# Relation-message sum moved from identity matmuls on the TensorEngine to reductions on the VectorEngine in the per-tile slot groups

A Trainium2 kernel in raw Bass, reviewed for correctness before it was run.

## The reference

~~~python
import numpy as np
import jax
import jax.numpy as jnp
def _softmax(x, axis=-1):
    return jax.nn.softmax(x, axis=axis)
def _gelu(x):
    return jax.nn.gelu(x, approximate=True)
def _silu(x):
    return jax.nn.silu(x)
def _sigmoid(x):
    return jax.nn.sigmoid(x)
def _layernorm(x, axis=-1, eps=1e-05):
    m = jnp.mean(x, axis=axis, keepdims=True)
    v = jnp.var(x, axis=axis, keepdims=True)
    return (x - m) / jnp.sqrt(v + eps)
def _scatter_add(tgt, idx, src, axis=0):
    return tgt.at[idx].add(src)
def _segment_sum(src, seg, n):
    return jax.ops.segment_sum(src, seg, n)
kernel_name = 'mk_gnn_resnorm_d1_gnn_r32_787cc8'
def setup_inputs(seed: int=0):
    np.random.seed(seed)
    _w = jnp.asarray
    def _rec_inputs():
        import jax
        import jax.numpy as jnp
        _gk = jax.random.key(seed)
        x = -0.0004942 + 1 * jax.random.normal(jax.random.fold_in(_gk, 1), (3125, 128), jnp.float32)
        _s = jax.random.randint(jax.random.fold_in(_gk, 2), (50000,), 0, 3125, jnp.int32)
        _d = jax.random.randint(jax.random.fold_in(_gk, 3), (50000,), 0, 3125, jnp.int32)
        _loop = jnp.arange(3125, dtype=jnp.int32)
        src = jnp.concatenate([_s, _d, _loop])
        dst = jnp.concatenate([_d, _s, _loop])
        _o = jnp.argsort(dst, stable=True)
        src = src[_o]
        dst = dst[_o]
        edge_type_16 = jax.random.randint(jax.random.fold_in(_gk, 12), (103125,), 0, 16, jnp.int32)
        edge_weight = jax.random.uniform(jax.random.fold_in(_gk, 13), (103125,), jnp.float32, 0.0, 0.999998)
        return (x, src, dst, edge_type_16, edge_weight)
    x, src, dst, edge_type_16, edge_weight = _rec_inputs()
    def _L0_gnn_setup():
        import jax, jax.numpy as jnp
        import numpy as np
        N, E, D, R, H, L = (30000, 15000, 128, 16, 4, 3)
        DH = D // H
        key = jax.random.key(seed)
        ks = jax.random.split(key, 16)
        s = 1.0 / np.sqrt(D)
        return {'feat': jax.random.normal(ks[0], (N, D), jnp.float32), 'src': jax.random.randint(ks[1], (E,), 0, N, jnp.int32), 'dst': jax.random.randint(ks[2], (E,), 0, N, jnp.int32), 'etype': jax.random.randint(ks[3], (E,), 0, R, jnp.int32), 'temporal_weight': jax.random.uniform(ks[4], (E,), jnp.float32), 'W_rel': jax.random.normal(ks[5], (L, R, D, D), jnp.float32) * s, 'b_rel': jnp.zeros((L, D), jnp.float32), 'W_loop': jax.random.normal(ks[6], (L, D, D), jnp.float32) * s, 'W_gat': jax.random.normal(ks[7], (L, D, D), jnp.float32) * s, 'attn_l': jax.random.normal(ks[8], (L, H, DH), jnp.float32) * s, 'attn_r': jax.random.normal(ks[9], (L, H, DH), jnp.float32) * s, 'b_gat': jnp.zeros((L, D), jnp.float32), 'W_fuse': jax.random.normal(ks[10], (2 * D, D), jnp.float32) * (1.0 / np.sqrt(2 * D)), 'b_fuse': jnp.zeros((D,), jnp.float32), 'W_gate': jax.random.normal(ks[11], (D + 1, D), jnp.float32) * s, 'b_gate': jnp.zeros((D,), jnp.float32)}
    _L0_gnn_all = _L0_gnn_setup()
    _L0_gnn_in = {k: v for k, v in _L0_gnn_all.items() if k in ('W_rel', 'b_rel', 'W_loop', 'W_gat', 'attn_l', 'attn_r', 'b_gat', 'W_fuse', 'b_fuse', 'W_gate', 'b_gate')}
    del _L0_gnn_all
    return {'x': x, 'src': src, 'dst': dst, 'edge_type_16': edge_type_16, 'edge_weight': edge_weight, 'L0_gnn_W_rel': _L0_gnn_in['W_rel'], 'L0_gnn_b_rel': _L0_gnn_in['b_rel'], 'L0_gnn_W_loop': _L0_gnn_in['W_loop'], 'L0_gnn_W_gat': _L0_gnn_in['W_gat'], 'L0_gnn_attn_l': _L0_gnn_in['attn_l'], 'L0_gnn_attn_r': _L0_gnn_in['attn_r'], 'L0_gnn_b_gat': _L0_gnn_in['b_gat'], 'L0_gnn_W_fuse': _L0_gnn_in['W_fuse'], 'L0_gnn_b_fuse': _L0_gnn_in['b_fuse'], 'L0_gnn_W_gate': _L0_gnn_in['W_gate'], 'L0_gnn_b_gate': _L0_gnn_in['b_gate']}
def reference(x, src, dst, edge_type_16, edge_weight, L0_gnn_W_rel, L0_gnn_b_rel, L0_gnn_W_loop, L0_gnn_W_gat, L0_gnn_attn_l, L0_gnn_attn_r, L0_gnn_b_gat, L0_gnn_W_fuse, L0_gnn_b_fuse, L0_gnn_W_gate, L0_gnn_b_gate):
    import jax
    import jax.numpy as jnp
    def _L0_gnn_ref(feat, src, dst, etype, temporal_weight, W_rel, b_rel, W_loop, W_gat, attn_l, attn_r, b_gat, W_fuse, b_fuse, W_gate, b_gate):
        import jax, jax.numpy as jnp
        import numpy as np
        N, E, D, R, H, L = (30000, 15000, 128, 16, 4, 3)
        DH = D // H
        n = feat.shape[0]
        h = feat
        tw_mean = jnp.mean(temporal_weight)
        for l in range(L):
            ht = jnp.einsum('nd,rdo->nro', h, W_rel[l])
            msg = ht[src, etype]
            h_rel = jax.ops.segment_sum(msg, dst, num_segments=n)
            h_rel = h_rel + h @ W_loop[l] + b_rel[l]
            z = (h @ W_gat[l]).reshape(n, H, DH)
            el = jnp.sum(z * attn_l[l], axis=-1)
            er = jnp.sum(z * attn_r[l], axis=-1)
            e = jax.nn.leaky_relu(el[src] + er[dst], 0.2)
            m = jax.ops.segment_max(e, dst, num_segments=n)
            ex = jnp.exp(e - m[dst])
            denom = jax.ops.segment_sum(ex, dst, num_segments=n)
            alpha = ex / denom[dst]
            h_gat = jax.ops.segment_sum(alpha[:, :, None] * z[src], dst, num_segments=n)
            h_gat = h_gat.reshape(n, D) + b_gat[l]
            hc = jnp.concatenate([h_rel, h_gat], axis=1) @ W_fuse + b_fuse
            if l == 0:
                avg = jnp.full((n, 1), tw_mean, dtype=hc.dtype)
                gate = jax.nn.sigmoid(jnp.concatenate([hc, avg], axis=1) @ W_gate + b_gate)
                hc = hc * gate
            h = jax.nn.relu(hc)
        return h
    x = _layernorm(x + _L0_gnn_ref(x, src, dst, edge_type_16, edge_weight, L0_gnn_W_rel, L0_gnn_b_rel, L0_gnn_W_loop, L0_gnn_W_gat, L0_gnn_attn_l, L0_gnn_attn_r, L0_gnn_b_gat, L0_gnn_W_fuse, L0_gnn_b_fuse, L0_gnn_W_gate, L0_gnn_b_gate), axis=-1)
    return x
_drawn_inputs = setup_inputs
def setup_inputs(seed=0):
    import zlib
    import numpy as np
    out = dict(_drawn_inputs(seed))
    spreads = {'L0_gnn_b_rel': (0.0, 0.302),
     'L0_gnn_b_gat': (0.0, 0.327),
     'L0_gnn_b_fuse': (0.0, 0.1),
     'L0_gnn_b_gate': (0.0, 0.497)}
    factors = {'L0_gnn_attn_r': 2.929}
    for name, (base, spread) in spreads.items():
        noise = np.random.default_rng([zlib.crc32(name.encode()), seed]).standard_normal(out[name].shape)
        drawn = base * np.exp(spread * noise) if base else spread * noise
        out[name] = jnp.asarray(drawn.astype(out[name].dtype))
    for name, factor in factors.items():
        out[name] = (out[name] * factor).astype(out[name].dtype)
    return out
~~~

## The kernel before

This version passed the check below.

Parts that the change does not touch are left out, as marked.

~~~python
from contextlib import ExitStack
import concourse.bass as bass
from concourse import mybir
ALU = mybir.AluOpType
ACT = mybir.ActivationFunctionType
AX = mybir.AxisListType
F32 = mybir.dt.float32
BF16 = mybir.dt.bfloat16
I32 = mybir.dt.int32
U32 = mybir.dt.uint32
P = 128
PAIR = 16
BLOCK = 64
ELL = BLOCK + PAIR
NEG = -1.0e30
LEAST = -1.0e37
SLOPE = 0.2
EPS = 1e-5
def gnn_kernel(nc, x, src, dst, etype, eweight, W_rel, b_rel, W_loop, W_gat, attn_l, attn_r, b_gat,
               W_fuse, b_fuse, W_gate, b_gate, out):
    N, D = x.shape
    E = src.shape[0]
    L, R = W_rel.shape[0], W_rel.shape[1]
    H, DH = attn_l.shape[1], attn_l.shape[2]
    assert D == P and H * DH == D
    T = -(-N // P)
    NP_ = T * P
    EP = 125
    EC = E // EP
    assert EP * EC == E
    ROW = 2 * D + H
    NULL = NP_ * R
    EX = DH + 1
    M_START, M_CNT, M_ID, M_ER = 0, 1, 2, 4
    M_LOOP = M_ER + H
    M_X = M_LOOP + D
    META = M_X + D
    ZW = D + H + H + D
    HB = 25
    assert EC % (3 * HB) == 0 and T % 2 == 1
    RC = R // 4
    assert RC * D == 512
    LOWER_BY = 16 * BLOCK // 2
    LO = 64
    HI = NP_ // LO
    CLS = P
    CONSTS = 17
    ROUNDS = EC // (3 * HB)
    ER_AHEAD = T - 2 * ROUNDS
    assert ER_AHEAD == 3 and ROUNDS % 2 == 1 and T > ROUNDS + 8
    assert HI == 2 * T and T <= HB
    with ExitStack() as ctx:
        def sb(name, shape, dt=F32):
            return ctx.enter_context(nc.sbuf_tensor(name, shape, dt))
        def ps(name, shape):
            return ctx.enter_context(nc.psum_tensor(name, shape, F32))
        def sem(name):
            return ctx.enter_context(nc.semaphore(name))
        def dram(name, shape, dt=F32):
            return nc.dram_tensor(name, shape, dt).ap()
# ... lines 61 to 114 left out
        HUB = T + 1
# ... lines 116 to 127 left out
        PAIRS = (HB + 1) // 2
        W = PAIRS * LO + HI * HB // 2
# ... lines 130 to 151 left out
        GROUPS = dict(A=8, B=8, t8=8, t7=7)
        PIECES = dict(t4=4, t2=2, t1=1)
        GA = ("A", "B", "t8", *PIECES)
        GK = dict(GROUPS, **PIECES)
        TAIL = GA[2:]
        room = meta_nat[:].rearrange("p t f -> p (t f)")
        slots, used = {}, 0
        slots["t8"] = scratch[:, 0:8 * ROW].rearrange("p (k f) -> p k f", k=8)
        for b in ("A", "B", "t7"):
            slots[b] = room[:, used:used + GK[b] * ROW].rearrange("p (k f) -> p k f", k=GK[b])
            used += GK[b] * ROW
        for b, first in zip(PIECES, (0, 4, 6)):
            slots[b] = slots["t7"][:, first:first + GK[b]]
        assert used <= T * META and 8 * ROW <= 3 * W
        stage_head = sb("stage_head", [P, PAIR], U32)
        stage_mid = {b: sb(f"stage_mid_{b}", [P, 8], U32) for b in "AB"}
        stage_tail = {b: sb(f"stage_{b}", [P, GK[b]], U32) for b in TAIL}
        stage_hub = {b: sb(f"stage_hub_{b}", [P, GK[b]], U32) for b in GA}
        stage_id = [sb(f"stage_id{i}", [P, 1], U32) for i in range(2)]
        blk_start = sb("blk_start", [P, 1])
        blk_left = sb("blk_left", [P, 1])
        blk_start_u = sb("blk_start_u", [P, 1], U32)
        blk_f = sb("blk_f", [P, 2, ELL])
        er_cur = sb("er_cur", [P, 1, H])
        raw = sb("raw", [P, 9, H])
        leaky = sb("leaky", [P, 9, H])
        top = sb("top", [P, 1, H])
        peak = sb("peak", [P, 1, H])
        logit = sb("logit", [P, 9, H])
        zx = sb("zx", [P, 9, H, EX])
        acc = sb("acc", [P, H, EX])
        rden = sb("rden", [P, H, 1])
        hg = sb("hg", [P, H, DH])
        hr = sb("hr", [P, D])
        hrT = sb("hrT", [P, P])
        hgT = sb("hgT", [P, P])
        hc = sb("hc", [P, P])
        th = sb("th", [P, P])
        y = sb("y", [P, D])
        yo = [sb(f"yo{i}", [P, D]) for i in range(2)]
        stats = sb("stats", [P, 6])
        mv = sb("mv", [P, 2])
        ve = sb("ve", [P, 1])
        nv = sb("newton", [P, 2])
        nv_i = sb("newton_i", [P, 1], I32)
        ps_rel = ps("ps_rel", [P, 512])
        ps_gat = ps("ps_gat", [P, 512])
        ps_mix = ps("ps_mix", [P, 512])
        ps_z = ps("ps_z", [P, 512])
        ps_tab = [ps(f"ps_tab{i}", [P, 512]) for i in range(2)]
        ps_cnt = ps("ps_cnt", [P, 512])
        ps_xT = [ps_rel[:, 0:P]] * 2 + [ps_mix[:, 0:P]] * 2
        mix = [ps_mix[:, 128 * i:128 * i + 128] for i in range(4)]
        wgt = ps_cnt[:, 0:9 * H].rearrange("p (k h o) -> p k h o", h=H, o=1)
        s_const = sem("const_ready")
        s_wload = sem("weights_loaded")
        s_wrload = sem("first_relation_weights_loaded")
        s_bload = sem("biases_loaded")
        s_dload = sem("dst_loaded")
        s_eload = sem("edges_loaded")
        s_ewload = sem("edge_weights_loaded")
        s_xload = sem("x_loaded_to_meta")
        s_xin = [sem(f"xin{i}_loaded") for i in range(4)]
        s_xin_used = [sem(f"xin{i}_used") for i in range(4)]
        s_xT_ps = sem("xT_in_psum")
        s_hT = [sem(f"hT{i}_ready") for i in range(4)]
        s_er_ps = sem("er_product_ready")
        s_er = sem("er_and_loop_of_natural_tile_ready")
        s_z_ps = sem("z_product_ready")
# ... lines 221 to 268 left out
        s_mid = {b: sem(f"next_{b}_staged") for b in "AB"}
        s_tail = sem("tail_staged")
        s_staged = sem("hub_indices_staged")
        s_blk = sem("block_step")
        s_landed = {b: sem(f"slots_{b}_landed") for b in GA[:2]}
        s_blk_ld = sem("block_fetched")
        s_landed |= {b: sem(f"slots_{b}_landed") for b in GA[2:]}
        s_lowered = sem("landed_counts_lowered")
        s_free = {b: sem(f"slots_{b}_free") for b in GROUPS}
        s_tile = sem("tile_started")
        s_raw = sem("raw_logits_ready")
        s_top = sem("running_top_ready")
        s_leaky = sem("leaky_ready")
        s_peak = sem("peak_ready")
        s_keep = sem("top_kept")
        s_logit = sem("logits_ready")
        s_wgt = sem("weights_ready")
        s_wcol = sem("weight_columns_ready")
        s_zx = sem("weighted_z_ready")
        s_scaled = sem("sums_rescaled")
        s_gat = sem("group_sum_ready")
        s_acc = sem("sums_updated")
        s_rden = sem("denominators_inverted")
        s_h2 = sem("node_sums_ready")
        s_T_ps = sem("node_sums_transposed")
        s_T = sem("transposed_sums_ready")
        s_fuse = sem("fused_in_psum")
        s_hc = sem("fused_ready")
        s_gate_ps = sem("gate_in_psum")
        s_th = sem("gate_ready")
        s_id = sem("ids_staged")
        s_norm = sem("norm_step")
# ... lines 301 to 307 left out
        def counter(eng, name, value):
            reg = eng.alloc_register(name)
            eng.reg_mov(reg, value)
            return reg
        def pair_loops(eng, first, pairs, in_first, n_lowered, n_land, pair):
            with eng.If(in_first > first):
                with eng.Fori(first, in_first):
# ... lines 315 to 333 left out
        def load_slots(eng, t):
# ... lines 335 to 339 left out
            return n, eng.snap(pairs, min_val=1, max_val=E // PAIR), eng.snap(in_first, min_val=1, max_val=BLOCK // PAIR)
        def tail_groups(eng, n, group):
            for b, mask in (("t8", 8), ("t7", 7)):
                has = counter(eng, f"has_{nc.next_id()}", 0)
                eng.reg_alu(has, n, mask, ALU.bitwise_and)
                with eng.If(eng.snap(has, min_val=0, max_val=mask) > 0):
                    group(b)
        def pieces(eng, n, run):
            for b, K in PIECES.items():
                has = counter(eng, f"has_{nc.next_id()}", 0)
# ... lines 350 to 354 left out
        def _(sp):
# ... lines 356 to 379 left out
            def load_tile(t, k):
# ... lines 381 to 384 left out
                else:
                    sp.dma_start(xin[k][:], x[bass.ds(t * P, P), :]).then_inc(s_xin[k], 16)
            def save_rows(t, k):
                to = table[0][bass.ds(t * (P * R), P * R), :].rearrange("(p r) f -> p (r f)", r=R)
# ... lines 389 to 422 left out
            sp.dma_start(meta_nat[:, 0:T - 1, M_X:META], x[0:(T - 1) * P, :].rearrange("(t p) d -> p t d", p=P)
                         ).then_inc(s_xload, 16)
            sp.dma_start(meta_nat[0:N - (T - 1) * P, T - 1, M_X:META], x[(T - 1) * P:N, :]).then_inc(s_xload, 16)
            for i in range(ROUNDS - 3, ROUNDS):
                round_(i, i % 2)
# ... lines 428 to 433 left out
        def _(pool):
# ... lines 435 to 454 left out
            g.memset(null_row[:, 0:2 * D], 0.0).then_inc(s_const, 1)
            g.memset(null_row[:, 2 * D:ROW], NEG).then_inc(s_const, 1)
            g.iota(meta_nat[:, :, M_ID], [[P, T]], base=0, channel_multiplier=1,
                   allow_small_or_imprecise_dtypes=True).then_inc(s_const, 1)
# ... lines 459 to 470 left out
            with pool.If(bad > 0):
# ... lines 472 to 482 left out
                with pool.Fori(0, EC) as c:
                    at = c * EP
                    pool.dma_start(sort_key[:], edge_cells[bass.ds(at, EP), :].bitcast(U32)).then_inc(s_sort_ld, 16)
                    pool.dma_start(sort_val[:], edge_rows_raw[bass.ds(at, EP), :]).then_inc(s_sort_ld, 16)
                    pool.dma_start(sort_keys[:], edge_cells[bass.ds(at, EP), :].bitcast(U32).rearrange("c o -> o c")
                                   .to_broadcast([EP, EP])).then_inc(s_sort_ld, 16)
# ... lines 489 to 515 left out
            by_rank = meta_ranked[:].rearrange("(t p) f -> p t f", p=P)
            pool.dma_start(meta[:, :, 0:M_ER], by_rank[:, :, 0:M_ER]).then_inc(s_meta_head, 16)
            pool.dma_start(meta[:, :, M_ER:META], by_rank[:, :, M_ER:META]).then_inc(s_meta, 16)
            pool.wait_ge(s_meta_cols, 3)
            for t in range(T):
                pool.indirect_dma_start(
                    out=ell[:, t, :], out_offset=None, in_=edge_rows[:],
                    in_offset=bass.IndirectOffsetOnAxis(ap=start_u[:, t:t + 1], axis=0)).then_inc(s_ell, 16)
            pool.wait_ge(s_slots_col, 1)
            pool.dma_start(tile_slots_dram[:], tile_slots_col[:]).then_inc(s_slots_saved, 16)
# ... lines 526 to 544 left out
            def gather(l, b, indices):
                for k in range(GK[b]):
                    pool.indirect_dma_start(
                        out=slots[b][:, k, :], out_offset=None, in_=table[l % 2],
                        in_offset=bass.IndirectOffsetOnAxis(ap=indices[:, k:k + 1], axis=0)
                    ).then_inc(s_landed[b], 16)
            def gather_hub(l, b):
                K = GK[b]
                pool.reg_add(at_now, at, 0)
                here = pool.snap(at_now, min_val=0, max_val=(HUB + 1) * ELL - K)
                g.tensor_copy(stage_hub[b][:].bitcast(I32), ell_flat[:, bass.ds(here, K)]).then_inc(s_staged, 1)
                pool.reg_add(at, at, K)
                pool.wait_ge(s_staged, n_staged)
                pool.reg_add(n_staged, n_staged, 1)
                gather(l, b, stage_hub[b])
            def next_block(t, first):
                def done():
                    pool.wait_ge(s_blk, n_blk)
                    pool.reg_add(n_blk, n_blk, 1)
                with pool.If(first):
                    g.tensor_copy(blk_start[:], meta[:, bass.ds(t, 1), M_START]).then_inc(s_blk, 1)
                    done()
                    g.tensor_copy(blk_left[:], meta[:, bass.ds(t, 1), M_CNT]).then_inc(s_blk, 1)
                    done()
                g.tensor_scalar(blk_start[:], blk_start[:], float(BLOCK), float(E), ALU.add, ALU.min
                                ).then_inc(s_blk, 1)
                done()
                g.tensor_scalar(blk_left[:], blk_left[:], -float(BLOCK), None, ALU.add).then_inc(s_blk, 1)
                done()
                g.tensor_copy(blk_start_u[:], blk_start[:]).then_inc(s_blk, 1)
                done()
                pool.indirect_dma_start(
                    out=ell[:, HUB, :], out_offset=None, in_=edge_rows[:],
                    in_offset=bass.IndirectOffsetOnAxis(ap=blk_start_u[:], axis=0)).then_inc(s_blk_ld, 16)
                pool.wait_ge(s_blk_ld, 16)
                pool.wait_ge(s_free["A"], n_free["A"])
# ... lines 581 to 586 left out
                done()
                g.tensor_scalar(blk_f[:, 1], ell[:, HUB, :], -float(NULL), None, ALU.add).then_inc(s_blk, 1)
                done()
                g.tensor_tensor(blk_f[:, 0], blk_f[:, 0], blk_f[:, 1], ALU.mult).then_inc(s_blk, 1)
                done()
                g.tensor_scalar(ell[:, HUB, :], blk_f[:, 0], float(NULL), None, ALU.add).then_inc(s_blk, 1)
                done()
            def store_tile(l, last):
# ... lines 595 to 597 left out
                else:
                    pool.wait_ge(s_yo, T if last else n_yo)
                    pool.reg_add(n_yo, n_yo, 1)
                pool.wait_ge(s_id, n_epi)
# ... lines 602 to 615 left out
            def tile(l, t):
# ... lines 617 to 635 left out
                with pool.If(pairs > BLOCK // PAIR):
# ... lines 637 to 641 left out
                    with pool.Fori(0, pool.snap(blocks, min_val=1, max_val=E // BLOCK)) as b:
# ... lines 643 to 646 left out
                        with pool.Fori(0, pool.snap(now, min_val=1, max_val=BLOCK // PAIR)):
                            for b in ("A", "B"):
                                free(b)
                                gather_hub(l, b)
                pool.wait_ge(s_tail, n_tail)
                pool.reg_add(n_tail, n_tail, 1)
                for is_hub, run in ((pairs > BLOCK // PAIR, lambda b: gather_hub(l, b)),
# ... lines 654 to 672 left out
        def _(act):
# ... lines 674 to 738 left out
            n_e = counter(act, "act_epi", 1)
            def group(K):
                act.wait_ge(s_logit, n_g)
                s.activation(wgt[:, 8 - K:9, :, 0], logit[:, 8 - K:9, :], ACT.Exp).then_inc(s_wgt, 1)
                s.activation(zx[:, 8 - K:8, :, DH], logit[:, 8 - K:8, :], ACT.Exp).then_inc(s_wcol, 1)
# ... lines 744 to 812 left out
        def _(pe):
            n_tab = counter(pe, "pe_tab", 1)
            def z_product(l, k, width):
                pe.wait_ge(s_rows, n_tab)
                pe.matmul(ps_z[:, 0:width], hT[k][:], wz[:, l, 0:width], start=True, stop=True).then_inc(s_z_ps, 1)
            def table_products(l, k, hT_count, width=ZW, mid=None, chunks=range(4)):
                if chunks[0] == 0:
                    pe.wait_ge(s_hT[k], hT_count)
# ... lines 821 to 838 left out
            def transpose_x(k):
                pe.wait_ge(s_xin[k], n_xin[k])
                pe.reg_add(n_xin[k], n_xin[k], 16)
                pe.transpose(ps_xT[k], xin[k][:], ident[:]).then_inc(s_xT_ps, 1)
            def transposed_x(k):
                pe.wait_ge(s_hT[k], n_hT[k])
# ... lines 845 to 891 left out
            pe.matmul(hist, zeros_bf[0:EP, 0:2 * LO], zeros_bf[0:EP, 0:2 * HI], start=False, stop=True,
                      skip_group_check=True).then_inc(s_hist, 1)
            pe.wait_ge(s_cnt, 1)
            halves = counts[:].rearrange("p (t o) c -> p c o t", o=2)
            pe.matmul(ps_rel[:, 0:T], lo_to_node[0][0][:], halves[:, 0, 0], start=True, stop=False)
            pe.matmul(ps_rel[:, 0:T], lo_to_node[1][0][:], halves[:, 1, 0], start=False, stop=False)
            pe.matmul(ps_rel[:, 0:T], lo_to_node[0][1][:], halves[:, 0, 1], start=False, stop=False)
            pe.matmul(ps_rel[:, 0:T], lo_to_node[1][1][:], halves[:, 1, 1], start=False, stop=True).then_inc(s_deg_nat, 1)
            pe.wait_ge(s_cls, 1)
            pe.wait_ge(s_er, T + 1)
# ... lines 902 to 917 left out
            for c in range(-(-T // 4)):
# ... lines 919 to 923 left out
                pe.matmul(place, upper_bf[:], oh_cls[:, :, tiles[0]:tiles[-1] + 1].rearrange("p v t -> p t v"),
                          start=True, stop=False, skip_group_check=True)
                pe.matmul(place, ones[:], diag[c % 2][:, 0:len(tiles)], start=False, stop=True,
                          skip_group_check=True).then_inc(s_place_ps, 1)
            LAST = 4
            with pe.Fori(0, (T - ROUNDS - 2 - LAST) // 2):
                natural_rows(1, next_x=True)
                natural_rows(0, next_x=True)
            pe.wait_ge(s_meta_cols, 3)
            pe.transpose(ps_cnt[0:T, 0:P], cnt_r[:], ident[:]).then_inc(s_deg_ps, 1)
            with pe.Fori(0, (LAST - 2) // 2):
                natural_rows(1, next_x=True)
                natural_rows(0, next_x=True)
            natural_rows(1, next_x=True)
            natural_rows(0)
            pe.wait_ge(s_bload, 16 * (5 + 3 * L))
            pe.wait_ge(s_slots, 16)
            n_land = {b: counter(pe, f"pe_land_{b}", 16 * GK[b]) for b in GA}
            n_g = counter(pe, "pe_group", 1)
            n_e = counter(pe, "pe_epi", 1)
            n_e0 = counter(pe, "pe_epi0", 1)
            n_lowered = counter(pe, "pe_lowered", 1)
            for b in GROUPS:
                pe.sem_inc(s_free[b], 1)
            def group(b, first=False, mid=None, n_slots=None):
                K = GK[b]
                def relation_sum(b):
                    pe.wait_ge(s_landed[b], n_land[b])
                    pe.reg_add(n_land[b], n_land[b], 16 * GK[b])
                    if first:
                        pe.wait_ge(s_h2, n_h)
                    for k in range(GK[b]):
                        pe.matmul(ps_rel[:, 0:D], ident[:], slots[b][:, k, 0:D], start=first and k == 0,
                                  stop=True, skip_group_check=True)
                if b == "t7":
                    pieces(pe, n_slots, relation_sum)
                else:
                    relation_sum(b)
                if mid:
                    mid()
                pe.wait_ge(s_zx, n_g)
                pe.wait_ge(s_wcol, n_g)
                zs = zx[:].rearrange("p k h e -> p k (h e)")
                W = H * EX
                for k in range(K):
                    mm = pe.matmul(ps_gat[:, 0:W], ident[:], zs[:, 8 - K + k, :], start=(k == 0),
                                   stop=(k == K - 1))
                    if k == 0:
                        mm.then_inc(s_free[b], 1)
                mm.then_inc(s_gat, 1)
                pe.reg_add(n_g, n_g, 1)
            def transpose_sums(l):
                pe.wait_ge(s_h2, n_h)
                pe.transpose(mix[0], hr[:], ident[:])
                pe.transpose(mix[1], hg[:].rearrange("p h c -> p (h c)"), ident[:]).then_inc(s_T_ps, 1)
            def fuse(l):
                pe.wait_ge(s_T, n_e)
                if l < L - 1:
                    pe.matmul(mix[2], wfuse[:, 0], hrT[:], start=True, stop=False)
                    pe.matmul(mix[2], wfuse[:, 1], hgT[:], start=False, stop=True).then_inc(s_fuse, 1)
                else:
                    pe.matmul(mix[2], ones[0:1, :], bfuse_row[:], start=True, stop=False)
                    pe.matmul(mix[2], hrT[:], wfuse[:, 0], start=False, stop=False)
# ... lines 987 to 991 left out
            def half_table(l):
                if l < L - 1:
                    table_products(l + 1, 0, n_hT[0], chunks=range(2))
            def rest_of_table(l):
                if l < L - 1:
                    table_products(l + 1, 0, n_hT[0], chunks=range(2, 4))
                    pe.reg_add(n_hT[0], n_hT[0], 1)
                if l == 0:
                    pe.reg_add(n_e0, n_e0, 1)
                pe.reg_add(n_e, n_e, 1)
            n_h = counter(pe, "pe_h2", 1)
            def tile(l, t, previous):
                n, pairs, in_first = load_slots(pe, t)
                split = previous and l < L - 1
                if previous:
                    group("A", first=True, mid=lambda: transpose_sums(l))
                    fuse(l)
                    group("B", mid=lambda: gate(l))
                    half_table(l)
                    if split:
                        with pe.If(in_first > 1):
                            group("A")
                    rest_of_table(l)
                    if split:
                        with pe.If(in_first > 1):
                            group("B")
                else:
                    group("A", first=True)
                    group("B")
                pair_loops(pe, 2 if split else 1, pairs, in_first, n_lowered, n_land,
                           lambda hub: (group("A"), group("B")))
                tail_groups(pe, n, lambda b: group(b, n_slots=n))
                pe.reg_add(n_h, n_h, 1)
            for l in range(L):
                tile(l, 0, False)
                with pe.Fori(1, T) as t:
                    tile(l, t, True)
                transpose_sums(l)
                fuse(l)
                gate(l)
                half_table(l)
                rest_of_table(l)
        @block.vector
        def _(dve):
            v = nc.vector
            done = 0
            def step(ins):
                nonlocal done
                done += 1
                ins.then_inc(s_v, 1)
                dve.wait_ge(s_v, done)
            dve.wait_ge(s_const, CONSTS)
# ... lines 1044 to 1091 left out
            dve.wait_ge(s_eload, 16 * 5)
            v.scalar_tensor_tensor(src_i[:], src_i[:], float(R), typ_i[:], ALU.mult, ALU.add).then_inc(s_edge_rows, 1)
            dve.wait_ge(s_deg_nat, 1)
            step(v.tensor_copy(degree[:], ps_rel[:, 0:T]))
# ... lines 1096 to 1101 left out
            step(v.tensor_tensor(dst_next[:], dst_i[:], dst_next[:], ALU.is_gt))
            v.tensor_reduce(unsorted_f[0:EP, :], dst_next[:], AX.X, ALU.add).then_inc(s_uns_in, 1)
            dve.wait_ge(s_cls_ps, 1)
            step(v.tensor_copy(cls_count[:], ps_gat[:, 0:T]))
            v.tensor_tensor_scan(cls_cum[:], ones[:, 0:T], cls_count[:], 0.0, ALU.mult, ALU.add
                                 ).then_inc(s_cls_cum, 1)
            dve.wait_ge(s_ewload, 16)
            v.tensor_reduce(wsum[0:EP, 0:1], ew[:], AX.X, ALU.add).then_inc(s_tws, 1)
            dve.wait_ge(s_above_ps, 1)
            step(v.tensor_copy(cls_above[:], ps_gat[:, 64:65]))
# ... lines 1112 to 1143 left out
            with dve.If(bad > 0):
                n_ld = counter(dve, "v_sort_ld", 48)
                n_cur = counter(dve, "v_sort_cur", 16)
                n_c = counter(dve, "v_sort_c", 1)
                def sort_step(ins):
                    ins.then_inc(s_sort_c, 1)
                    dve.wait_ge(s_sort_c, n_c)
                    dve.reg_add(n_c, n_c, 1)
# ... lines 1152 to 1156 left out
                with dve.Fori(0, EC):
# ... lines 1158 to 1169 left out
                    sort_step(v.tensor_scalar(sort_f[:, 3:4], sort_f[:, 2:3], 0.0, float(NP_), ALU.is_gt, ALU.mult))
                    v.tensor_tensor(sort_cell[:], sort_f[:, 3:4], sort_f[:, 0:1], ALU.add).then_inc(s_sort_v, 1)
            dve.wait_ge(s_meta_head, 16)
            v.tensor_copy(start_u[:], meta[:, :, M_START]).then_inc(s_meta_cols, 1)
            v.tensor_copy(id_u[:], meta[:, :, M_ID]).then_inc(s_meta_cols, 1)
            v.tensor_copy(cnt_r[:], meta[:, :, M_CNT]).then_inc(s_meta_cols, 1)
            dve.wait_ge(s_deg_ps, 1)
            step(v.tensor_reduce(tile_slots_f[:], ps_cnt[0:T, 0:P], AX.X, ALU.max))
# ... lines 1178 to 1181 left out
            step(v.scalar_tensor_tensor(ell_valid, ell[:, 0:T], -float(NULL), ell_valid, ALU.add, ALU.mult))
            v.tensor_scalar(ell[:, 0:T], ell_valid, float(NULL), None, ALU.add).then_inc(s_ell_ok, 1)
            dve.wait_ge(s_ell_ok, 1)
            v.tensor_copy(ell[:, T], ell[:, 0]).then_inc(s_ell_ok, 1)
# ... lines 1186 to 1190 left out
            v.memset(slots["t7"], 0.0)
            v.memset(stage_tail["t8"][:].bitcast(I32), 0).then_inc(s_tail, 1)
            dve.wait_ge(s_ell_ok, 2)
            v.memset(acc[:], 0.0).then_inc(s_acc, 1)
# ... lines 1195 to 1212 left out
            def copy_indices(to, at, K):
                here = dve.snap(at, min_val=0, max_val=(T + 1) * ELL - K)
                return v.tensor_copy(to.bitcast(I32), ell_flat[:, bass.ds(here, K)])
            def stage_mids(b):
                dve.wait_ge(s_mid[b], n_mid[b])
                dve.reg_add(n_mid[b], n_mid[b], 1)
                copy_indices(stage_mid[b][:], mid_at, 8).then_inc(s_mid[b], 1)
                dve.reg_add(mid_at, mid_at, 8)
            def stage_tails(t, n, in_first):
                dve.wait_ge(s_tail, n_tail)
                dve.reg_add(n_tail, n_tail, 1)
                for b, K in [(b, GK[b]) for b in TAIL]:
                    dve.reg_alu(piece_at, n, PAIR - 2 * K, ALU.bitwise_and)
                    dve.reg_alu(piece_at, piece_at, dve.snap(in_first * PAIR + t * ELL), ALU.add)
                    copy_indices(stage_tail[b][:], piece_at, K)
                ins = v.memset(slots["t7"][:, :, 2 * D:ROW], LEAST)
                ins.then_inc(s_tail, 1)
            def stage_next_head(t):
                dve.wait_ge(s_head, n_head)
                dve.reg_add(n_head, n_head, 1)
                v.tensor_copy(stage_head[:].bitcast(I32), ell_flat[:, bass.ds((t + 1) * ELL, PAIR)]).then_inc(s_head, 1)
            def stage_ids(l, t, last=False):
                if not last:
                    dve.wait_ge(s_stored, n_stored)
                if l < L - 1:
                    dve.reg_add(n_stored, n_stored, 16)
                elif not last:
                    dve.wait_ge(s_out, n_id_out)
                    dve.reg_add(n_id_out, n_id_out, 16)
                v.tensor_copy(stage_id[last][:].bitcast(I32), id_u[:, bass.ds(t, 1)].bitcast(I32)).then_inc(s_id, 1)
            def group(b, stage=False, n_slots=None, meanwhile=None):
                K = GK[b]
                lo = 8 - K
                def landed(b):
                    dve.wait_ge(s_landed[b], n_land[b])
                    dve.reg_add(n_land[b], n_land[b], 16 * GK[b])
                if b == "t7":
                    dve.wait_ge(s_tail, n_tail)
                    pieces(dve, n_slots, landed)
                else:
                    landed(b)
                if stage:
                    stage_mids(b)
                dve.wait_ge(s_acc, n_g)
                v.tensor_tensor(raw[:, lo:8], slots[b][:, :, 2 * D:ROW], er_cur[:].to_broadcast([P, K, H]), ALU.add
                                ).then_inc(s_raw, 1)
                dve.wait_ge(s_raw, n_g)
                v.tensor_reduce(top[:, 0], raw[:, lo:9].rearrange("p k h -> p h k"), AX.X, ALU.max
                                ).then_inc(s_top, 1)
                v.scalar_tensor_tensor(leaky[:, lo:9], raw[:, lo:9], SLOPE, raw[:, lo:9], ALU.mult, ALU.max
                                       ).then_inc(s_leaky, 1)
                dve.wait_ge(s_top, n_g)
                v.scalar_tensor_tensor(peak[:], top[:], SLOPE, top[:], ALU.mult, ALU.max).then_inc(s_peak, 1)
                dve.wait_ge(s_leaky, n_g)
                v.tensor_copy(raw[:, 8:9], top[:]).then_inc(s_keep, 1)
                dve.wait_ge(s_peak, n_g)
                v.tensor_tensor(logit[:, lo:9], leaky[:, lo:9], peak[:].to_broadcast([P, K + 1, H]), ALU.subtract
                                ).then_inc(s_logit, 1)
                dve.wait_ge(s_keep, n_g)
                dve.wait_ge(s_wgt, n_g)
                v.tensor_tensor(zx[:, lo:8, :, 0:DH], slots[b][:, :, D:2 * D].rearrange("p k (h c) -> p k h c", h=H),
                                wgt[:, lo:8].to_broadcast([P, K, H, DH]), ALU.mult).then_inc(s_zx, 1)
                v.tensor_tensor(acc[:], acc[:], wgt[:, 8].to_broadcast([P, H, EX]), ALU.mult
                                ).then_inc(s_scaled, 1)
                if meanwhile:
                    meanwhile()
                dve.wait_ge(s_scaled, n_g)
                dve.wait_ge(s_gat, n_g)
                v.tensor_tensor(acc[:], acc[:], ps_gat[:, 0:H * EX].rearrange("p (h e) -> p h e", h=H), ALU.add
                                ).then_inc(s_acc, 1)
                dve.reg_add(n_g, n_g, 1)
            def start_tile(t):
                v.tensor_copy(er_cur[:], meta[:, bass.ds(t, 1), M_ER:M_LOOP])
                v.memset(raw[:, 8:9], LEAST).then_inc(s_tile, 1)
                dve.wait_ge(s_tile, n_t)
                dve.reg_add(n_t, n_t, 1)
            def end_tile(t):
                dve.wait_ge(s_acc, n_g)
                v.reciprocal(rden[:], acc[:, :, DH:EX]).then_inc(s_rden, 1)
                v.tensor_tensor(hr[:], ps_rel[:, 0:D], meta[:, bass.ds(t, 1), M_LOOP:M_X].rearrange("p o f -> p (o f)"),
                                ALU.add)
                dve.wait_ge(s_rden, n_rd)
                dve.reg_add(n_rd, n_rd, 1)
                v.tensor_tensor(hg[:], acc[:, :, 0:DH], rden[:].to_broadcast([P, H, DH]), ALU.mult
                                ).then_inc(s_h2, 1)
            n_rd = counter(dve, "v_rden", 1)
            def norm_step(ins):
                ins.then_inc(s_norm, 1)
                dve.wait_ge(s_norm, n_norm)
                dve.reg_add(n_norm, n_norm, 1)
            def epilogue(l, t, last=False):
                if l == 0:
                    dve.wait_ge(s_th, n_e)
                    v.scalar_tensor_tensor(th[:], th[:], 1.0, hc[:], ALU.add, ALU.mult).then_inc(s_gated, 1)
                    dve.wait_ge(s_gated, n_e)
                    v.tensor_scalar(hT[0][:], th[:], 0.5, 0.0, ALU.mult, ALU.max).then_inc(s_hT[0], 1)
                    dve.reg_add(n_e, n_e, 1)
                elif l == L - 1:
                    for _ in range(3):
                        norm_step(v.tensor_scalar(nv[:, 1:2], nv[:, 0:1], nv[:, 0:1], ve[:], ALU.mult, ALU.mult))
                        norm_step(v.tensor_scalar(nv[:, 1:2], nv[:, 1:2], -0.5, 1.5, ALU.mult, ALU.add))
                        norm_step(v.tensor_tensor(nv[:, 0:1], nv[:, 0:1], nv[:, 1:2], ALU.mult))
                    if not last:
                        dve.wait_ge(s_out, n_out)
                        dve.reg_add(n_out, n_out, 16)
                    v.tensor_scalar(yo[last][:], y[:], mv[:, 0:1], nv[:, 0:1], ALU.subtract, ALU.mult).then_inc(s_yo, 1)
            def norm_statistics(l, t):
                if l == L - 1:
                    dve.wait_ge(s_fuse, n_f)
                    dve.reg_add(n_f, n_f, 1)
                    norm_step(v.scalar_tensor_tensor(y[:], mix[2], 0.0, meta[:, bass.ds(t, 1), M_X:META]
                                                     .rearrange("p o f -> p (o f)"), ALU.max, ALU.add))
                    norm_step(v.bn_stats(stats[:], y[:]))
                    norm_step(v.bn_aggr(mv[:], stats[:]))
                    norm_step(v.tensor_scalar(ve[:], mv[:, 1:2], EPS, None, ALU.add))
                    norm_step(v.tensor_scalar(nv_i[:], ve[:].bitcast(I32), 1, None, ALU.logical_shift_right))
                    norm_step(v.tensor_scalar(nv[:, 0:1].bitcast(I32), nv_i[:], -1.0, float(0x5f3759df),
                                              ALU.mult, ALU.add))
            n_f = counter(dve, "v_fuse", (L - 1) * T + 1)
            def between(l, t, previous):
                stage_next_head(t)
                if previous is not None:
                    stage_ids(l, previous)
                    norm_statistics(l, previous)
            def tile(l, t, previous):
                n, pairs, in_first = load_slots(dve, t)
                start_tile(t)
                dve.reg_mov(mid_at, t * ELL + PAIR)
                group("A", stage=True, meanwhile=lambda: stage_tails(t, n, in_first))
                group("B", stage=True, meanwhile=lambda: between(l, t, previous))
                if previous is not None:
                    epilogue(l, previous)
                pair_loops(dve, 1, pairs, in_first, n_lowered, n_land,
                           lambda hub: (group("A", not hub), group("B", not hub)))
                tail_groups(dve, n, lambda b: group(b, n_slots=n))
                end_tile(t)
            for l in range(L):
                if l:
                    dve.wait_ge(s_rows, T + 1 + l * T)
                tile(l, 0, None)
                with dve.Fori(1, T) as t:
                    tile(l, t, t - 1)
                stage_ids(l, T - 1, last=True)
                norm_statistics(l, T - 1)
                epilogue(l, T - 1, last=True)
_INS = ['x', 'src', 'dst', 'edge_type_16', 'edge_weight', 'L0_gnn_W_rel', 'L0_gnn_b_rel', 'L0_gnn_W_loop',
        'L0_gnn_W_gat', 'L0_gnn_attn_l', 'L0_gnn_attn_r', 'L0_gnn_b_gat', 'L0_gnn_W_fuse', 'L0_gnn_b_fuse',
        'L0_gnn_W_gate', 'L0_gnn_b_gate']
def kernel(**inputs):
# ... lines 1362 to 1366 left out
    for name in _INS:
        a = _np.ascontiguousarray(inputs[name])
        arrays[f"in_{name}"] = a
        args.append(nc.dram_tensor(f"in_{name}", a.shape, mybir.dt.from_np(a.dtype), kind="ExternalInput").ap())
    out = nc.dram_tensor("out", inputs["x"].shape, F32, kind="ExternalOutput").ap()
# ... lines 1372 to 1375 left out
~~~

## The change

The per-node sum of relation messages was built by up to eight identity matmuls per slot group into `ps_rel`. The change has the VectorEngine reduce each group's `slots[b][:, :, 0:D]` over the slot axis while ScalarE computes the exponentials. The first group of a tile writes SBUF `rel` directly, and later groups write `rel_part` in PSUM and add it to `rel`. The TensorEngine is left with the weighted-z sum only, and unused `t7` slots are zeroed so that one reduction can cover all seven.

~~~diff
--- before.py
+++ after.py
@@ -179,8 +179,9 @@
         peak = sb("peak", [P, 1, H])
         logit = sb("logit", [P, 9, H])
         zx = sb("zx", [P, 9, H, EX])
         acc = sb("acc", [P, H, EX])
+        rel = sb("rel", [P, D])
         rden = sb("rden", [P, H, 1])
         hg = sb("hg", [P, H, DH])
         hr = sb("hr", [P, D])
         hrT = sb("hrT", [P, P])
@@ -201,8 +202,9 @@
         ps_tab = [ps(f"ps_tab{i}", [P, 512]) for i in range(2)]
         ps_cnt = ps("ps_cnt", [P, 512])
         ps_xT = [ps_rel[:, 0:P]] * 2 + [ps_mix[:, 0:P]] * 2
         mix = [ps_mix[:, 128 * i:128 * i + 128] for i in range(4)]
+        rel_part = ps_rel[:, 0:D]
         wgt = ps_cnt[:, 0:9 * H].rearrange("p (k h o) -> p k h o", h=H, o=1)
         s_const = sem("const_ready")
         s_wload = sem("weights_loaded")
         s_wrload = sem("first_relation_weights_loaded")
@@ -281,8 +283,9 @@
         s_leaky = sem("leaky_ready")
         s_peak = sem("peak_ready")
         s_keep = sem("top_kept")
         s_logit = sem("logits_ready")
+        s_part = sem("relation_part_summed")
         s_wgt = sem("weights_ready")
         s_wcol = sem("weight_columns_ready")
         s_zx = sem("weighted_z_ready")
         s_scaled = sem("sums_rescaled")
@@ -944,25 +947,12 @@
             n_e0 = counter(pe, "pe_epi0", 1)
             n_lowered = counter(pe, "pe_lowered", 1)
             for b in GROUPS:
                 pe.sem_inc(s_free[b], 1)
-            def group(b, first=False, mid=None, n_slots=None):
+            def group(b, mid=None):
                 K = GK[b]
-                def relation_sum(b):
-                    pe.wait_ge(s_landed[b], n_land[b])
-                    pe.reg_add(n_land[b], n_land[b], 16 * GK[b])
-                    if first:
-                        pe.wait_ge(s_h2, n_h)
-                    for k in range(GK[b]):
-                        pe.matmul(ps_rel[:, 0:D], ident[:], slots[b][:, k, 0:D], start=first and k == 0,
-                                  stop=True, skip_group_check=True)
-                if b == "t7":
-                    pieces(pe, n_slots, relation_sum)
-                else:
-                    relation_sum(b)
                 if mid:
                     mid()
-                pe.wait_ge(s_zx, n_g)
                 pe.wait_ge(s_wcol, n_g)
                 zs = zx[:].rearrange("p k h e -> p k (h e)")
                 W = H * EX
                 for k in range(K):
@@ -1003,9 +993,9 @@
             def tile(l, t, previous):
                 n, pairs, in_first = load_slots(pe, t)
                 split = previous and l < L - 1
                 if previous:
-                    group("A", first=True, mid=lambda: transpose_sums(l))
+                    group("A", mid=lambda: transpose_sums(l))
                     fuse(l)
                     group("B", mid=lambda: gate(l))
                     half_table(l)
                     if split:
@@ -1015,13 +1005,13 @@
                     if split:
                         with pe.If(in_first > 1):
                             group("B")
                 else:
-                    group("A", first=True)
+                    group("A")
                     group("B")
                 pair_loops(pe, 2 if split else 1, pairs, in_first, n_lowered, n_land,
                            lambda hub: (group("A"), group("B")))
-                tail_groups(pe, n, lambda b: group(b, n_slots=n))
+                tail_groups(pe, n, group)
                 pe.reg_add(n_h, n_h, 1)
             for l in range(L):
                 tile(l, 0, False)
                 with pe.Fori(1, T) as t:
@@ -1224,10 +1214,10 @@
                 for b, K in [(b, GK[b]) for b in TAIL]:
                     dve.reg_alu(piece_at, n, PAIR - 2 * K, ALU.bitwise_and)
                     dve.reg_alu(piece_at, piece_at, dve.snap(in_first * PAIR + t * ELL), ALU.add)
                     copy_indices(stage_tail[b][:], piece_at, K)
-                ins = v.memset(slots["t7"][:, :, 2 * D:ROW], LEAST)
-                ins.then_inc(s_tail, 1)
+                v.memset(slots["t7"][:, :, 0:D], 0.0)
+                v.memset(slots["t7"][:, :, 2 * D:ROW], LEAST).then_inc(s_tail, 1)
             def stage_next_head(t):
                 dve.wait_ge(s_head, n_head)
                 dve.reg_add(n_head, n_head, 1)
                 v.tensor_copy(stage_head[:].bitcast(I32), ell_flat[:, bass.ds((t + 1) * ELL, PAIR)]).then_inc(s_head, 1)
@@ -1239,9 +1229,9 @@
                 elif not last:
                     dve.wait_ge(s_out, n_id_out)
                     dve.reg_add(n_id_out, n_id_out, 16)
                 v.tensor_copy(stage_id[last][:].bitcast(I32), id_u[:, bass.ds(t, 1)].bitcast(I32)).then_inc(s_id, 1)
-            def group(b, stage=False, n_slots=None, meanwhile=None):
+            def group(b, stage=False, n_slots=None, meanwhile=None, first=False):
                 K = GK[b]
                 lo = 8 - K
                 def landed(b):
                     dve.wait_ge(s_landed[b], n_land[b])
@@ -1267,16 +1257,21 @@
                 v.tensor_copy(raw[:, 8:9], top[:]).then_inc(s_keep, 1)
                 dve.wait_ge(s_peak, n_g)
                 v.tensor_tensor(logit[:, lo:9], leaky[:, lo:9], peak[:].to_broadcast([P, K + 1, H]), ALU.subtract
                                 ).then_inc(s_logit, 1)
+                v.tensor_reduce(rel[:] if first else rel_part, slots[b][:, :, 0:D].rearrange("p k d -> p d k"), AX.X,
+                                ALU.add).then_inc(s_part, 1)
                 dve.wait_ge(s_keep, n_g)
                 dve.wait_ge(s_wgt, n_g)
                 v.tensor_tensor(zx[:, lo:8, :, 0:DH], slots[b][:, :, D:2 * D].rearrange("p k (h c) -> p k h c", h=H),
                                 wgt[:, lo:8].to_broadcast([P, K, H, DH]), ALU.mult).then_inc(s_zx, 1)
                 v.tensor_tensor(acc[:], acc[:], wgt[:, 8].to_broadcast([P, H, EX]), ALU.mult
                                 ).then_inc(s_scaled, 1)
                 if meanwhile:
                     meanwhile()
+                if not first:
+                    dve.wait_ge(s_part, n_g)
+                    v.tensor_tensor(rel[:], rel[:], rel_part, ALU.add)
                 dve.wait_ge(s_scaled, n_g)
                 dve.wait_ge(s_gat, n_g)
                 v.tensor_tensor(acc[:], acc[:], ps_gat[:, 0:H * EX].rearrange("p (h e) -> p h e", h=H), ALU.add
                                 ).then_inc(s_acc, 1)
@@ -1288,9 +1283,9 @@
                 dve.reg_add(n_t, n_t, 1)
             def end_tile(t):
                 dve.wait_ge(s_acc, n_g)
                 v.reciprocal(rden[:], acc[:, :, DH:EX]).then_inc(s_rden, 1)
-                v.tensor_tensor(hr[:], ps_rel[:, 0:D], meta[:, bass.ds(t, 1), M_LOOP:M_X].rearrange("p o f -> p (o f)"),
+                v.tensor_tensor(hr[:], rel[:], meta[:, bass.ds(t, 1), M_LOOP:M_X].rearrange("p o f -> p (o f)"),
                                 ALU.add)
                 dve.wait_ge(s_rden, n_rd)
                 dve.reg_add(n_rd, n_rd, 1)
                 v.tensor_tensor(hg[:], acc[:, :, 0:DH], rden[:].to_broadcast([P, H, DH]), ALU.mult
@@ -1337,9 +1332,9 @@
             def tile(l, t, previous):
                 n, pairs, in_first = load_slots(dve, t)
                 start_tile(t)
                 dve.reg_mov(mid_at, t * ELL + PAIR)
-                group("A", stage=True, meanwhile=lambda: stage_tails(t, n, in_first))
+                group("A", stage=True, meanwhile=lambda: stage_tails(t, n, in_first), first=True)
                 group("B", stage=True, meanwhile=lambda: between(l, t, previous))
                 if previous is not None:
                     epilogue(l, previous)
                 pair_loops(dve, 1, pairs, in_first, n_lowered, n_land,
~~~

## The check

The check is the build for the chip, then a run in the instruction-level simulator with its race detector on. The run must end, and the outputs must be finite and agree with the reference within bounds. The ways it can end:

A. it passes
B. a data race: two accesses to the same memory (SBUF, PSUM or DRAM) that nothing orders, a PSUM bank conflict among them
C. a semaphore race: a wait that different increments can meet, or an increment or clear that is not ordered with a wait and can change what the wait sees
D. deadlock or hang: instructions wait on each other for ever, whether the build finds the cycle, the simulator stops, or the run times out
E. NaN or inf turns up in an output or on the way
F. wrong values: finite, but they differ from the reference by more than the check allows
G. a read of memory that was never written or still holds another tile's data, or an access out of bounds
H. the build refuses the kernel: no space, an operand or instruction that the hardware rules do not allow, or a check of the builder such as low-precision accumulation
I. the chip stops the program with an error

## The review, before the run

**1. `zx`, DVE and ACT to PE (least trusted).** Two engines write `zx`.
- DVE writes columns 0:DH with `v.tensor_tensor(zx[:, lo:8, :, 0:DH], ...).then_inc(s_zx, 1)`.
- ACT writes column DH with `s.activation(zx[:, 8 - K:8, :, DH], ...).then_inc(s_wcol, 1)`.

PE reads both through `zs[:, 8 - K + k, :]`, which spans all H*EX = 132 columns. The old code waited on `s_zx` and `s_wcol`; the new `group` keeps only `pe.wait_ge(s_wcol, n_g)`.

`s_wcol` does not imply `s_zx`. ACT needs only `s_logit`, then issues its two Exps back to back. DVE's multiply needs the first Exp (`s_wgt`) and is a sibling of the second. No other edge leads from the multiply to PE for that group. Group A's `mid` waits on `s_h2` of the previous tile.

The timing is bad as well. After `s_logit`, ACT handles 36 and then 32 elements. By the Trainium skill's ScalarE page that is about 0.2 µs each, so `s_wcol` can rise after about 0.45 µs. DVE now runs the new `tensor_reduce` over 8 × 128 = 1024 elements first, about 1.07 µs at one element per cycle, and only then begins the 1024-element multiply. Without a table load, PE reads `zx` before DVE starts to write it. With a load delaying the first Exp, the two overlap. On group A of tile 0, no shown line initialises columns 0:DH, so PE could also pick up NaN there.

**2. `slots[b]`, DVE against Pool's gathers.** PE raises `s_free[b]` on its k = 0 matmul. Previously that came after `s_zx`, so DVE had finished reading the z columns. Now `s_free` can rise after `s_wcol` while DVE is still in the reduction over 0:D or the multiply over D:2D. Pool's next gather into the same slots is then unordered with those reads. This is a second consequence of the same missing wait.

**3. `ps_gat`.** PE overwrites it in group n+1 only after `s_wcol`. That descends from `s_logit`, which DVE issues after `dve.wait_ge(s_acc, n_g)`. The previous accumulation has therefore read the bank. Safe.

**4. `ps_rel` / `rel_part`.** Only DVE touches this bank during tiles. Its first write is in group B of tile 0, after group A's `s_gat`, which follows PE's earlier transposes into the bank. PE had waited on `s_hT` for their evacuation. The output is fp32, and the later add has a single PSUM input. No bank conflict found.

**5. `rel` and `s_part`.** Every executed group adds one to `s_part` and one to `n_g`, so `dve.wait_ge(s_part, n_g)` matches in the loops and tails. The first group's write to `rel` is ordered before group B's add by `s_acc`. The last add precedes the `s_acc` producer on DVE's queue, and `end_tile` waits on that. Safe.

**6. `t7` zeroing.** `pieces` may fill only some of the seven slots. The new memset of 0:D, with LEAST in the logit columns, makes absent slots add zero. Both memsets precede the `s_tail` increment, which Pool waits on before gathering. Old z data stays finite and gets zero weight. Safe.

**7. Counters.** DVE still waits on `s_landed` before reading slots; PE no longer reads them. PE's `n_land` no longer advances, but nothing shown compares it. Average degree is 103125/3125 = 33, so blocks past 64 are unlikely. The dropped initial `s_h2` wait protected PE writes to `ps_rel` that no longer exist.

**8. Build, space, numerics.** `rel` costs 512 bytes per partition, with one more semaphore. The reduction shape [P,128,8] to [P,128] is right. Only the fp32 summation order changes.

No wait cycle was found: removing a wait cannot create one, and `s_part` is raised by DVE before it waits. The unordered `zx` accesses begin in the first group executed.

Chances: A 3%, B 82%, C 1%, D 1%, E 6%, F 2%, G 4%, H 1%, I 0%.

Forecast: B

## The result

The version read memory that it had not written, or went out of bounds.

~~~text
RuntimeError: Attempt to read data for sbuf tensor zx (id: 112) accessed memory that's partially uninitialized
~~~

## The repair

A later version passed the same check. Against the failing version:

~~~diff
--- before.py
+++ after.py
@@ -946,18 +946,19 @@
             n_e = counter(pe, "pe_epi", 1)
             n_e0 = counter(pe, "pe_epi0", 1)
             n_lowered = counter(pe, "pe_lowered", 1)
             for b in GROUPS:
                 pe.sem_inc(s_free[b], 1)
             def group(b, mid=None):
                 K = GK[b]
                 if mid:
                     mid()
+                pe.wait_ge(s_zx, n_g)
                 pe.wait_ge(s_wcol, n_g)
                 zs = zx[:].rearrange("p k h e -> p k (h e)")
                 W = H * EX
                 for k in range(K):
                     mm = pe.matmul(ps_gat[:, 0:W], ident[:], zs[:, 8 - K + k, :], start=(k == 0),
                                    stop=(k == K - 1))
                     if k == 0:
                         mm.then_inc(s_free[b], 1)
                 mm.then_inc(s_gat, 1)
~~~

## Why

**The fault.** PE's new `group` starts its matmuls on `zx` without waiting for the engine that writes most of it. Two engines fill `zx`:

- DVE writes columns 0:DH with `v.tensor_tensor(zx[:, lo:8, :, 0:DH], ...)`, which ends in `.then_inc(s_zx, 1)`.
- ACT writes column DH with `s.activation(zx[:, 8 - K:8, :, DH], logit[:, 8 - K:8, :], ACT.Exp).then_inc(s_wcol, 1)`.

Each matmul takes `zs[:, 8 - K + k, :]`, which is all H*EX = 4 × 33 = 132 columns of a slot. Of these, 4 come from ACT and 128 from DVE.

The change removed PE's relation matmuls and, in the same hunk, deleted `pe.wait_ge(s_zx, n_g)`. Only `pe.wait_ge(s_wcol, n_g)` was left. That wait covers 4 of the 132 columns. The deleted wait had nothing to do with the relation sum.

**Order of events.** In a group, DVE raises `s_logit`. ACT then runs its two Exps in turn, raising `s_wgt` and `s_wcol`. Meanwhile DVE runs the added `v.tensor_reduce(rel[:] if first else rel_part, ...)` and only afterwards reaches the `zx` multiply, which needs `s_wgt` as well. Nothing makes `s_wcol` wait for that multiply, so PE may read first.

The trip can be counted out. Group A of tile 0 in layer 0 is the first group. It has K = 8 and lo = 0, so its multiply writes 0:DH of all eight slots PE ever reads, and its second Exp writes DH of all eight. Once both have finished, every byte PE can read in `zx` has been written. A read of unwritten `zx` must therefore fall in this first group, before the multiply has finished writing. At that point column DH can be written while 0:DH is not, and this fits the message's "partially uninitialized" on tensor `zx`.

**The repair.** One line returns: `pe.wait_ge(s_zx, n_g)` ahead of `pe.wait_ge(s_wcol, n_g)`. PE's `n_g` starts at 1 and grows by one per group, and DVE increments `s_zx` once per group. The wait is met only after that group's multiply has completed. This is a cure: it puts back the missing edge for every group, where a memset of `zx` would only have silenced the uninitialised read.

The same line also restores the order on the slots. PE raises `s_free[b]` on its k = 0 matmul. Without the wait, that could come while DVE was still reading `slots[b]` for the reduction or the multiply, and Pool could gather over those bytes.

The repair touches nothing else. The DVE reduction, `rel`, `rel_part`, `s_part`, the `t7` zeroing and the removal of PE's landed waits all remain, and that version passes. None of them is the cause. The reduction can lengthen DVE's path to the multiply, but the missing order would exist without it.

**What is not settled.** The message names the tensor, not the instruction or the trip; these follow from the counting above. It does not show whether the race detector would have objected to the same pair had the timing let DVE write first. It also does not show whether the early `s_free` would have been reported in later groups. Neither case was run.

## On a chip

Yes, by the code: PE could multiply unwritten (first group), stale or half-updated columns of `zx`, and Pool could overwrite slots that DVE is still reading, so the attention and relation sums could be wrong, and no shown line of the kernel would report it. This rests on the code and on the Trainium skill's architecture overview, which says that engines run in parallel and are ordered only by semaphores; no chip run is shown.

## The review in hindsight

The review named the cause exactly: PE waits on `s_wcol` alone, `s_wcol` does not imply `s_zx`, and the matmul spans all 132 columns. It then chose B at 82% and gave G 4%.

The step that went wrong is the weighing of "On group A of tile 0, no shown line initialises columns 0:DH, so PE could also pick up NaN there". That was treated as a side effect. Yet the review's own closing line puts the fault "in the first group executed", and its timing says that without a table load PE reads `zx` before DVE starts to write it.

A missing wait on a buffer's first use can be a read of memory that nothing has written yet. `zx` comes from a bare `sb("zx", [P, 9, H, EX])`, and the multiply is the only shown writer of 0:DH. These lines pointed to G as a likely first symptom, with the missing order as its root. Which checker would speak first could not be known for certain, but G deserved far more than 4%.

The second consequence, the early release through `s_free[b]`, is sound reasoning from the code, and the same repaired line closes it.

## What to carry to other kernels

When work moves from one engine to another and its waits go with it, check each deleted wait against the operands that the remaining instructions still read. If two engines fill one tile, the reader needs a wait on both, unless one engine's signal provably follows the other's write. Check also which buffers are released by the instruction that lost its wait. When forecasting the symptom, ask whether the first unordered read falls on the buffer's first use: there it can surface as an uninitialised read instead of a reported race.
